# A change to a kernel

A Trainium2 kernel in raw Bass. Each change is traced through the code before it is run; then its result is given, and at the end why.

## The inputs

The reference program's inputs, by name, type and shape:

~~~text
x: float32 [8, 512, 320]
ctx_2048: float32 [8, 1601, 512]
fside_Bx4x4_0: float32 [8, 4, 4]
L0_xattn_w_q: float32 [320, 320]
L0_xattn_w_k: float32 [512, 320]
L0_xattn_w_v: float32 [512, 320]
L0_xattn_w_k_ip: float32 [512, 320]
L0_xattn_w_v_ip: float32 [512, 320]
L0_xattn_w_out: float32 [320, 320]
L0_xattn_b_out: float32 [320]
~~~

## The kernel

This version passes the check below. Parts that the changes do not touch are left out, as marked.

~~~python
import numpy as np
import concourse.bass as bass
from concourse import mybir
from contextlib import ExitStack
FP32 = mybir.dt.float32
BF16 = mybir.dt.bfloat16
ALU = mybir.AluOpType
ACT = mybir.ActivationFunctionType
AX = mybir.AxisListType
B, S, D, C = 8, 512, 320, 512
HEADS, DH = 20, 16
TOKENS = 1601
IPT = 8
TEXT = TOKENS - IPT
KEYS = 1600
GH = 4
NG = HEADS // GH
GR = GH * DH
CT = C // 128
QT = S // 128
FULL = KEYS // 128
TAIL = KEYS - FULL * 128
TAILV = TEXT - FULL * 128
KT = FULL + 1
HALF = KEYS // 2
CHUNK = HALF // 2
QHALF = S // 2
VW = DH + 1
PARTS = 3
K_BLOCKS = (0, 0, 0, 1, 1, 2)
Q_BLOCKS = (0, 1, 2, 0, 1, 0)
STACK = len(K_BLOCKS) * DH
ROWS = STACK + PARTS
SLOTS = (0, 1, 2, 3, 2)
EXPS = FULL * GH + GH // 2
UNITS = GH * QT * 2
SCALE = float(DH) ** -0.5
NEG = -10000.0
GRID_W, GRID_H = 32, 16
V_EARLY = 6
def work_plan(first, last):
    plan = {(0, 4): ("Q", 2), (0, 12): ("IP", 2), (1, 8): ("Q", 3), (1, 9): ("IP", 3),
            (2, 8): ("Q", 4), (2, 10): ("IP", 4), (2, 11): ("WA",), (2, 12): ("WB",),
            (4, 9): ("TA",), (4, 10): ("TB",)}
    plan.update({(0, t - 1): ("V", t) for t in range(V_EARLY, KT)})
    k_turns = {2: ((0, 0), (0, 1), (0, 2), (0, 3)), 3: ((1, 4), (1, 5), (1, 6), (1, 7)),
               4: ((1, 11), (1, 12), (2, 1), (2, 3))}
    if not first:
        plan.update({(1, t): ("OUT", t) for t in range(QT)})
    if not last:
        k_turns.update({5: ((3, 0), (3, 1), (3, 2), (3, 3)), 6: ((3, 6), (3, 7), (3, 8), (3, 9))})
        plan.update({(3, 4): ("Q", 5), (3, 5): ("IP", 5), (3, 11): ("Q", 6), (3, 12): ("IP", 6)})
        plan.update({(4, kt): ("V", t) for t, kt in enumerate((2, 4, 6, 8, 11, 12))})
    for group, turns in k_turns.items():
        plan.update({at: ("K", group, n // 2, n % 2) for n, at in enumerate(turns)})
    return plan
SPLITS = ((("K", 2, 0), ("K", 2, 1), ("Q", 2)), (("K", 3, 0), ("K", 3, 1), ("Q", 3), ("K", 4, 0)), (("K", 4, 1), ("Q", 4)),
          (("K", 5, 0), ("K", 5, 1), ("Q", 5), ("K", 6, 0), ("K", 6, 1), ("Q", 6)), ())
NEG_AT = 11
INVERT_AT = (2, 5, 2, 5, 2)
def work_order(first, last):
    plan, order = work_plan(first, last), {}
    for g in range(NG):
        for kt in range(KT):
            if kt == NEG_AT and not (last and g == NG - 1):
                order["NEG", g + 1] = len(order)
            piece = plan.get((g, kt))
            if piece is not None and (piece[0] != "K" or piece[3] == 0):
                order[piece[:3] if piece[0] == "K" else piece] = len(order)
    return order
PRO = [("KIP",), ("VIP",)] + [p for g in (0, 1) for p in (("K", g, 0), ("K", g, 1), ("Q", g), ("IP", g))]
PRO += [("V", t) for t in range(V_EARLY)] + [("NEG", 0)]
PRO_ORDER = {p: n for n, p in enumerate(PRO)}
FIRST_WORK = len(work_order(True, False))
LOOP_WORK = len(work_order(False, False))
UNITS_AT = ((3, 3, 3, 3, 3, 3, 3, 3, 3, 3, 2), (3, 3, 4, 3, 3, 3, 3, 3, 3, 2, 2), (3, 4, 3, 4, 3, 3, 3, 2, 3, 2, 2),
            (0, 0, 0, 4, 4, 4, 5, 4, 4, 4, 3), (3, 3, 3, 3, 3, 3, 3, 3, 3, 3, 2))
PLACES = ((0, 0, 0, 0), (1, 0, 0, 0), (1, 0, 1, 0), (1, 0, 1, 1), (1, 1, 1, 1), (1, 1, 1, 2))
LAST_PLACES = ((0, 0, 0, 0), (1, 0, 0, 0), (1, 1, 0, 0), (1, 1, 1, 0))
assert all(sum(u) == UNITS for u in UNITS_AT)
def units_at(g, kt):
    if kt >= len(UNITS_AT[g]):
        return PLACES[0]
    return (LAST_PLACES if kt == len(UNITS_AT[g]) - 1 else PLACES)[UNITS_AT[g][kt]]
def exps_of(kt):
    return range(GH) if kt < FULL else range(GH // 2)
def cross_attention(nc, x, x_t, ctx_t, ctx_ip_t, boxes, grid, own_rows, ident, w_q, w_k, w_v, w_k_ip, w_v_ip,
                    w_out, b_out, out):
    scratch_k = nc.dram_tensor("scratch_k", (NG, PARTS, GR, KEYS), BF16, kind="Internal").ap()
    scratch_q = nc.dram_tensor("scratch_q", (NG, PARTS, GR, S), BF16, kind="Internal").ap()
    scratch_r = nc.dram_tensor("scratch_r", (GH, S), FP32, kind="Internal").ap()
    ctx = ExitStack()
    with ctx:
        def sb(name, shape, dt=FP32):
            return ctx.enter_context(nc.sbuf_tensor(name, shape, dt))
        def sem(name):
            return ctx.enter_context(nc.semaphore(name))
        wq = sb("wq", [128, 3, D])
        wk = sb("wk", [128, CT, D])
        wv = sb("wv", [128, CT, D])
        wout = sb("wout", [128, 4, D])
        own = sb("own", [128, 8])
        ident_f = sb("ident_f", [128, 128])
        ident_b = sb("ident_b", [128, 128], BF16)
        grid_sb = sb("grid_sb", [128, 2, QT])
        box = sb("box", [128, B, 4, 4])
        inside = sb("inside", [128, B, QT, 4])
        cmp = sb("cmp", [128, B, QT, 4])
        outside = sb("outside", [128, B, QT])
        mask = sb("mask", [128, B, QT, IPT])
        ctxt = sb("ctxt", [128, CT, KEYS])
        xt = sb("xt", [128, 3, S])
        xres = sb("xres", [128, QT, D])
        k_parts = sb("k_parts", [128, PARTS, HALF], BF16)
        k_rest = sb("k_rest", [128, 2, CHUNK])
        q_full = sb("q_full", [128, QHALF])
        q_rest = sb("q_rest", [128, QHALF])
        q_parts = sb("q_parts", [128, PARTS, QHALF], BF16)
        k_stack = sb("k_stack", [128, 4, GH, KEYS], BF16)
        q_stack = sb("q_stack", [128, 4, GH, S], BF16)
        v_ones = sb("v_ones", [128, KT, HEADS * VW])
        probs = sb("probs", [128, 2, GH, S])
        probs_tail = sb("probs_tail", [128, GH // 2, S])
        half_max = sb("half_max", [128, UNITS])
        neg_max = sb("neg_max", [128, UNITS // 2])
        neg_rest = sb("neg_rest", [128, UNITS // 2])
        neg_parts = sb("neg_parts", [128, 8, UNITS // 2], BF16)
        neg_rows = sb("neg_rows", [PARTS * UNITS // 2, 128], BF16)
        zero = sb("zero", [128, 1])
        o_sum = sb("o_sum", [128, S])
        sums = sb("sums", [128, GH * S // 128])
        recips = sb("recips", [128, GH * S // 128])
        r_wide = sb("r_wide", [128, S])
        o_t = sb("o_t", [128, 4, S])
        out_sb = sb("out_sb", [128, 2, D])
        kip = sb("kip", [128, NG, B * IPT])
        vip = sb("vip", [128, 3, B * IPT])
        kip_own = sb("kip_own", [128, NG, 8, IPT])
        vip_own = sb("vip_own", [128, 3, 8, IPT])
        s_ip = sb("s_ip", [128, QT, HEADS * IPT])
        p_ip = sb("p_ip", [128, QT, HEADS * IPT])
        ip_max = sb("ip_max", [128, QT, HEADS])
        ip_sum = sb("ip_sum", [128, QT, HEADS])
        early = probs[:, :, :, :].rearrange("p a h n -> p (a h n)")
        wk_ip = early[:, 0:CT * D].rearrange("p (c n) -> p c n", c=CT)
        wv_ip = early[:, CT * D:2 * CT * D].rearrange("p (c n) -> p c n", c=CT)
        ctx_ip = early[:, 2 * CT * D:2 * CT * D + CT * B * IPT].rearrange("p (c n) -> p c n", c=CT)
        exp_bank = ctx.enter_context(nc.psum_tensor("exp_bank", [128, 2, 512], FP32))
        max_bank = ctx.enter_context(nc.psum_tensor("max_bank", [128, 4, 512], FP32))
        pv_bank = ctx.enter_context(nc.psum_tensor("pv_bank", [128, 512], FP32))
        work_bank = ctx.enter_context(nc.psum_tensor("work_bank", [128, 512], FP32))
        weights_ip_loaded = sem("weights_ip_loaded")
        weights_loaded = sem("weights_loaded")
        consts_loaded = sem("consts_loaded")
        ctx_loaded = sem("ctx_loaded")
        x_loaded = sem("x_loaded")
        residual_loaded = sem("residual_loaded")
        cleared = sem("cleared")
        mask_step = sem("mask_step")
        k_high = sem("k_high")
        k_mid = sem("k_mid")
        k_split = sem("k_split")
        k_stored = sem("k_stored")
        q_step = sem("q_step")
        q_stored = sem("q_stored")
        stack_loaded = [sem(f"stack_loaded{g}") for g in range(NG)]
        scores_ready = sem("scores_ready")
        probs_ready = sem("probs_ready")
        pv_done = sem("pv_done")
        max_scores = sem("max_scores")
        max_taken = sem("max_taken")
        neg_step = sem("neg_step")
        neg_loaded = sem("neg_loaded")
        o_read = sem("o_read")
        sums_loaded = sem("sums_loaded")
        recips_ready = sem("recips_ready")
        recips_stored = sem("recips_stored")
        r_wide_loaded = sem("r_wide_loaded")
        o_scaled = sem("o_scaled")
        o_packed = sem("o_packed")
        kip_ready = sem("kip_ready")
        vip_ready = sem("vip_ready")
        ip_step = sem("ip_step")
        ip_exp = sem("ip_exp")
        ip_exp_sum = sem("ip_exp_sum")
        ones_ready = sem("ones_ready")
        work_full = sem("work_full")
        work_empty = sem("work_empty")
        out_stored = [sem(f"out_stored{i}") for i in range(2)]
        def work_number(b, piece, first, last):
            local = work_order(first, last)[piece]
            if first:
                return len(PRO) + local
            return b * LOOP_WORK + (len(PRO) + FIRST_WORK - LOOP_WORK + local)
        def batches(eng, body):
            body(0, True, False)
            with eng.Fori(1, B - 1) as b:
                body(b, False, False)
            body(B - 1, False, True)
        block = ctx.enter_context(nc.Block())
        @block.sync
        def _(sp):
            def store_k(b, g):
                sp.wait_ge(k_split, (b * NG + g) * 2 + 2)
                for half in range(2):
                    sp.dma_start(scratch_k[g % NG, :, :, half * HALF:(half + 1) * HALF].rearrange("a r n -> r a n"),
                                 k_parts[half * GR:(half + 1) * GR, :, :]).then_inc(k_stored, 16)
            def store_q(b, g):
                sp.wait_ge(q_step, (b * NG + g) * 4 + 4)
                for half in range(2):
                    sp.dma_start(scratch_q[g % NG, :, :, half * QHALF:(half + 1) * QHALF].rearrange("a r n -> r a n"),
                                 q_parts[half * GR:(half + 1) * GR, :, :]).then_inc(q_stored, 16)
            def slot_free(b, g, early_batch):
                if g == 4:
                    sp.wait_ge(scores_ready, (b * NG + g - 1) * EXPS)
                elif g == 2:
                    if not early_batch:
                        sp.wait_ge(scores_ready, (b * NG + g - 2) * EXPS)
                elif not early_batch:
                    sp.wait_ge(scores_ready, (b * NG + g - NG + 1) * EXPS)
            def load_k(b, g):
                sp.wait_ge(k_stored, (b * NG + g + 1) * 32)
                for n, part in enumerate(K_BLOCKS):
                    sp.dma_start(k_stack[n * DH:(n + 1) * DH, SLOTS[g % NG], :, :],
                                 scratch_k[g % NG, part].rearrange("(h i) n -> i h n", i=DH))\
                      .then_inc(stack_loaded[g % NG], 16)
            def load_q(b, g):
                sp.wait_ge(q_stored, (b * NG + g + 1) * 32)
                for n, part in enumerate(Q_BLOCKS):
                    sp.dma_start(q_stack[n * DH:(n + 1) * DH, SLOTS[g % NG], :, :],
                                 scratch_q[g % NG, part].rearrange("(h i) n -> i h n", i=DH))\
                      .then_inc(stack_loaded[g % NG], 16)
            def stack_group(b, g, early_batch):
                store_k(b, g)
                slot_free(b, g, early_batch)
                load_k(b, g)
                store_q(b, g)
                load_q(b, g)
            def load_ctx(b):
                for c in range(CT):
                    sp.dma_start(ctxt[:, c, :], ctx_t[b, c * 128:(c + 1) * 128, :]).then_inc(ctx_loaded, 16)
            def load_x(b):
                sp.dma_start(xt[:, 0:2, :], x_t[b, 0:256, :].rearrange("(c p) n -> p c n", p=128)).then_inc(x_loaded, 16)
                sp.dma_start(xt[0:64, 2, :], x_t[b, 256:D, :]).then_inc(x_loaded, 16)
            def normalise(group_no, g, out_done):
                sp.wait_ge(o_read, group_no + 1)
                sp.dma_start(sums[:, :], o_sum[DH:128:32, :]).then_inc(sums_loaded, 16)
                sp.wait_ge(recips_ready, group_no + 1)
                sp.dma_start(scratch_r.rearrange("h (c n) -> (h c) n", n=GH * S // 128), recips[:, :])\
                  .then_inc(recips_stored, 16)
                sp.wait_ge(recips_stored, (group_no + 1) * 16)
                sp.dma_start(r_wide[:, :], scratch_r.unsqueeze(1).to_broadcast([GH, 32, S])).then_inc(r_wide_loaded, 16)
                sp.wait_ge(o_scaled, group_no + 1)
                if out_done is not None:
                    sp.wait_ge(work_full, out_done + 1)
                for h in range(GH):
                    row = (g % 2) * GR + h * DH
                    sp.dma_start(o_t[row:row + DH, g // 2, :], o_sum[h * 32:h * 32 + DH, :]).then_inc(o_packed, 16)
            def store_out(b, t, number):
                sp.wait_ge(work_empty, number + 1)
                sp.dma_start(out[b, t * 128:(t + 1) * 128, :], out_sb[:, t % 2, :]).then_inc(out_stored[t % 2], 16)
            sp.dma_start(ctx_ip, ctx_ip_t.rearrange("(c p) n -> p c n", p=128)).then_inc(weights_ip_loaded, 16)
            sp.dma_start(wk_ip, w_k_ip.rearrange("(c p) n -> p c n", p=128)).then_inc(weights_ip_loaded, 16)
            sp.dma_start(wv_ip, w_v_ip.rearrange("(c p) n -> p c n", p=128)).then_inc(weights_ip_loaded, 16)
            sp.dma_start(wk[:, :, :], w_k.rearrange("(c p) n -> p c n", p=128)).then_inc(weights_loaded, 16)
            load_ctx(0)
            load_x(0)
            sp.dma_start(wq[:, 0:2, :], w_q[0:256, :].rearrange("(c p) n -> p c n", p=128)).then_inc(weights_loaded, 16)
            sp.dma_start(wq[0:64, 2, :], w_q[256:D, :]).then_inc(weights_loaded, 16)
            sp.dma_start(wv[:, :, :], w_v.rearrange("(c p) n -> p c n", p=128)).then_inc(weights_loaded, 16)
            sp.dma_start(wout[:, 0:2, :], w_out[0:256, :].rearrange("(c p) n -> p c n", p=128)).then_inc(weights_loaded, 16)
            sp.dma_start(wout[0:64, 2, :], w_out[256:D, :]).then_inc(weights_loaded, 16)
            sp.dma_start(wout[96:97, 2, :], b_out.unsqueeze(0)).then_inc(weights_loaded, 16)
            stack_group(0, 0, True)
            stack_group(0, 1, True)
            def body(b, first, last):
                number = lambda piece: work_number(b, piece, first, last)
                for g in range(NG):
                    group_no = b * NG + g
                    if g == 0 and not first:
                        sp.dma_start(xres[:, :, :], x[b - 1].rearrange("(t p) d -> p t d", p=128))\
                          .then_inc(residual_loaded, 16)
                    if g == 3:
                        slot_free(b, 4, first)
                        load_k(b, 4)
                        load_q(b, 4)
                    if g == 1 and not first:
                        for t in range(QT):
                            store_out(b - 1, t, number(("OUT", t)))
                    if g or not first:
                        normalise(group_no - 1, (g - 1) % NG, number(("OUT", QT - 1)) if g == 1 and not first else None)
                    if g < 2:
                        stack_group(b, g + 2, first)
                    elif g == 2:
                        store_k(b, 4)
                        if not last:
                            sp.wait_ge(work_full, number(("K", 4, 1)) + 1)
                            load_ctx(b + 1)
                        store_q(b, 4)
                        if not last:
                            sp.wait_ge(work_full, number(("Q", 4)) + 1)
                            load_x(b + 1)
                    elif g == 3:
                        if not last:
                            stack_group(b, 5, False)
                            stack_group(b, 6, False)
            batches(sp, body)
            end = len(PRO) + FIRST_WORK + (B - 2) * LOOP_WORK + len(work_order(False, True))
            sp.dma_start(xres[:, :, :], x[B - 1].rearrange("(t p) d -> p t d", p=128)).then_inc(residual_loaded, 16)
            normalise(B * NG - 1, NG - 1, None)
            for t in range(QT):
                store_out(B - 1, t, end + t)
            for i in range(2):
                sp.wait_ge(out_stored[i], B * QT // 2 * 16)
        @block.tensor
        def _(pe):
            def bank_free(number):
                if number is not None:
                    pe.wait_ge(work_empty, number)
            def k_piece(g, c, ct_range, number):
                for ct in ct_range:
                    for half in range(2):
                        keys = half * HALF + c * CHUNK
                        last = nc.tensor.matmul(work_bank[half * GR:(half + 1) * GR, 0:CHUNK],
                                                wk[:, ct, (g % NG) * GR:(g % NG + 1) * GR], ctxt[:, ct, keys:keys + CHUNK],
                                                start=(ct == 0), stop=(ct == CT - 1))
                if ct_range[-1] == CT - 1:
                    last.then_inc(work_full, 1)
            def q_piece(g, number):
                for ct, rows in enumerate((128, 128, 64)):
                    for half in range(2):
                        last = nc.tensor.matmul(work_bank[half * GR:(half + 1) * GR, 0:QHALF],
                                                wq[0:rows, ct, (g % NG) * GR:(g % NG + 1) * GR],
                                                xt[0:rows, ct, half * QHALF:(half + 1) * QHALF],
                                                start=(ct == 0), stop=(ct == 2))
                last.then_inc(work_full, 1)
            def ip_piece(g, q_number, kip_count):
                pe.wait_ge(work_empty, q_number + 1)
                pe.wait_ge(kip_ready, kip_count)
                for n in range(2):
                    last = nc.tensor.matmul(work_bank[:, n * 64:(n + 1) * 64], q_full[:, n * 128:(n + 1) * 128],
                                            kip_own[:, g % NG, :, :].rearrange("p h t -> p (h t)"), start=True, stop=True)
                last.then_inc(work_full, 1)
            def v_piece(t):
                if t < FULL:
                    for ct in range(CT):
                        last = nc.tensor.matmul(work_bank[:, 0:D], ctxt[:, ct, t * 128:(t + 1) * 128], wv[:, ct, :],
                                                start=(ct == 0), stop=(ct == CT - 1))
                else:
                    for ct in range(CT):
                        for odd in range(2):
                            last = nc.tensor.matmul(work_bank[odd * TAIL:odd * TAIL + TAILV, 0:D],
                                                    ctxt[:, ct, FULL * 128:TEXT], wv[:, ct, :],
                                                    start=(ct == 0), stop=(ct == CT - 1))
                last.then_inc(work_full, 1)
            def out_piece(t):
                for k, rows in enumerate((128, 128, 97, 128)):
                    last = nc.tensor.matmul(work_bank[:, 0:D], o_t[0:rows, k, t * 128:(t + 1) * 128], wout[0:rows, k, :],
                                            start=(k == 0), stop=(k == 3))
                last.then_inc(work_full, 1)
            def negative_piece(group_no):
                pe.wait_ge(neg_step, group_no * 5 + 5)
                nc.tensor.transpose(work_bank[:, :].bitcast(BF16)[:, 0:128],
                                    neg_parts[:, :, :].rearrange("p a m -> p (a m)"), ident_b[:, :]).then_inc(work_full, 1)
            def work(b, piece, first, last, kt, g):
                number = lambda p: work_number(b, p, first, last)
                kind = piece[0]
                if kind == "K":
                    if piece[3] == 0:
                        pe.wait_ge(work_empty, number(piece[:3]))
                        if piece[1] == 5 and piece[2] == 0:
                            pe.wait_ge(ctx_loaded, (b + 2) * CT * 16)
                    k_piece(piece[1], piece[2], range(2) if piece[3] == 0 else range(2, CT), None)
                    return
                pe.wait_ge(work_empty, number(piece))
                if kind == "Q":
                    if piece[1] == 5:
                        pe.wait_ge(x_loaded, (b + 2) * 32)
                    q_piece(piece[1], None)
                elif kind == "IP":
                    ip_piece(piece[1], number(("Q", piece[1])), b + (2 if piece[1] >= NG else 1))
                elif kind == "V":
                    v_piece(piece[1])
                elif kind == "OUT":
                    if piece[1] == 0:
                        pe.wait_ge(o_packed, b * NG * 64)
                    out_piece(piece[1])
                elif kind == "WA":
                    pe.wait_ge(vip_ready, b + 1)
                    nc.tensor.matmul(work_bank[64:128, 0:D], vip_own[:, 1, :, :].rearrange("p h t -> p (h t)"),
                                     wout[:, 1, :], start=True, stop=True).then_inc(work_full, 1)
                elif kind == "WB":
                    nc.tensor.matmul(work_bank[0:64, 0:D], vip_own[:, 0, :, :].rearrange("p h t -> p (h t)"),
                                     wout[:, 0, :], start=True, stop=True)
                    nc.tensor.matmul(work_bank[64:96, 0:D], vip_own[0:64, 2, 0:GH, :].rearrange("p h t -> p (h t)"),
                                     wout[0:64, 2, :], start=True, stop=True).then_inc(work_full, 1)
                elif kind == "TA":
                    pe.wait_ge(ip_step, b * 5 + 5)
                    for t in range(QT):
                        last_mm = nc.tensor.transpose(work_bank[:, t * 128:(t + 1) * 128], p_ip[:, t, 0:128], ident_f[:, :])
                    last_mm.then_inc(work_full, 1)
                elif kind == "TB":
                    for t in range(QT):
                        last_mm = nc.tensor.transpose(work_bank[0:96, t * 128:(t + 1) * 128], p_ip[:, t, 64:160], ident_f[:, :])
                    last_mm.then_inc(work_full, 1)
            def max_unit(group_no, g, u, first_group):
                h, t, half = u // (2 * QT), u // 2 % QT, u % 2
                if not (first_group and u < 2):
                    pe.wait_ge(max_taken, group_no * UNITS + u - 1)
                slot = SLOTS[g % NG]
                for c in range(2):
                    keys = half * HALF + c * CHUNK
                    last = nc.tensor.matmul(max_bank[:, (u % 2) * 2 + c, 0:CHUNK],
                                            q_stack[0:STACK, slot, h, t * 128:(t + 1) * 128],
                                            k_stack[0:STACK, slot, h, keys:keys + CHUNK], start=True, stop=True)
                last.then_inc(max_scores, 1)
            def exp_tile(group_no, g, kt, j, first_group):
                n, slot = kt * GH + j, SLOTS[g]
                if not (first_group and n < 2):
                    pe.wait_ge(probs_ready, group_no * EXPS + n - 1)
                if kt < FULL:
# ... lines 422 to 430 left out
            def pv_tile(group_no, g, kt):
                pe.wait_ge(probs_ready, group_no * EXPS + kt * GH + len(exps_of(kt)))
                if kt == 0:
                    pe.wait_ge(o_read, group_no)
                for h in range(GH):
                    head = g * GH + h
                    p = probs[:, kt % 2, h, :] if kt < FULL else probs_tail[:, h // 2, :]
                    last = nc.tensor.matmul(pv_bank[h * 32:h * 32 + VW, :], v_ones[:, kt, head * VW:(head + 1) * VW], p,
                                            start=(kt == 0), stop=(kt == FULL))
                last.then_inc(pv_done, 1)
# ... lines 441 to 479 left out
            def body(b, first, last):
                plan = work_plan(first, last)
                for g in range(NG):
                    group_no = b * NG + g
                    units = iter(range(UNITS))
                    def next_units(n):
                        for _ in range(n):
                            u = next(units)
                            if u == 0:
                                nb = b + 1 if g < NG - 1 else b + 2
                                pe.wait_ge(stack_loaded[(g + 1) % NG], nb * 192)
                            max_unit(group_no + 1, g + 1, u, False)
                    pe.wait_ge(neg_loaded, (group_no + 1) * 16)
                    for kt in range(KT):
                        places = (0,) * 4 if last and g == NG - 1 else units_at(g, kt)
                        exp_tile(group_no, g, kt, 0, first and g == 0)
                        next_units(places[0])
                        exp_tile(group_no, g, kt, 1, first and g == 0)
                        if kt:
                            pv_tile(group_no, g, kt - 1)
                        elif g or not first:
                            pv_tile(group_no - 1, (g - 1) % NG, FULL)
                        next_units(places[1])
                        if kt == NEG_AT and not (last and g == NG - 1):
                            pe.wait_ge(work_empty, work_number(b, ("NEG", g + 1), first, last))
                            negative_piece(group_no + 1)
                        if kt < FULL:
                            exp_tile(group_no, g, kt, 2, first and g == 0)
                            next_units(places[2])
                            exp_tile(group_no, g, kt, 3, first and g == 0)
                        if (g, kt) in plan:
                            work(b, plan[g, kt], first, last, kt, g)
                        next_units(places[3])
            batches(pe, body)
            pv_tile(B * NG - 1, NG - 1, FULL)
            end = len(PRO) + FIRST_WORK + (B - 2) * LOOP_WORK + len(work_order(False, True))
            pe.wait_ge(o_packed, B * NG * 64)
            for t in range(QT):
# ... lines 518 to 520 left out
        def _(act):
            def copy(dst, src):
                return nc.scalar.activation(dst, src, ACT.Copy)
            def k_first_part(b, g, c, number):
                act.wait_ge(work_full, number + 1)
                if c == 0:
                    act.wait_ge(k_stored, (b * NG + g) * 32)
                copy(k_parts[:, 0, c * CHUNK:(c + 1) * CHUNK], work_bank[:, 0:CHUNK]).then_inc(k_high, 1)
            def q_copy(b, g, number):
                act.wait_ge(work_full, number + 1)
                act.wait_ge(q_step, (b * NG + g) * 4)
                copy(q_full[:, :], work_bank[:, 0:QHALF]).then_inc(work_empty, 1)
            def v_copy(b, t, number, reused):
                act.wait_ge(work_full, number + 1)
                if reused:
                    act.wait_ge(pv_done, (b * NG - 1) * KT + t + 1)
                v = v_ones[:, t, :].rearrange("p (h d) -> p h d", d=VW)
                w = work_bank[:, 0:D].rearrange("p (h d) -> p h d", d=DH)
                if t < FULL:
                    copy(v[:, :, 0:DH], w[:, :, :]).then_inc(work_empty, 1)
                else:
                    copy(v[0:TAILV, 0:HEADS:2, 0:DH], w[0:TAILV, 0:HEADS:2, :])
                    copy(v[TAIL:TAIL + TAILV, 1:HEADS:2, 0:DH], w[TAIL:TAIL + TAILV, 1:HEADS:2, :]).then_inc(work_empty, 1)
            def negative_copy(group_no, g, number, first_group):
                act.wait_ge(work_full, number + 1)
                if not first_group:
                    act.wait_ge(neg_loaded, group_no * 16)
                copy(neg_rows[:, :], work_bank[:, :].bitcast(BF16)[0:PARTS * UNITS // 2, 0:128]).then_inc(work_empty, 1)
                act.wait_ge(work_empty, number + 1)
                act.dma_start(q_stack[STACK:ROWS, SLOTS[g % NG], :, :], neg_rows[:, :]).then_inc(neg_loaded, 16)
# ... lines 551 to 563 left out
            def o_copy(group_no):
                act.wait_ge(pv_done, (group_no + 1) * KT)
                act.wait_ge(o_packed, group_no * 64)
                copy(o_sum[:, :], pv_bank[:, :]).then_inc(o_read, 1)
# ... lines 568 to 577 left out
            for t in range(V_EARLY):
                v_copy(0, t, PRO_ORDER["V", t], False)
            negative_copy(0, 0, PRO_ORDER["NEG", 0], True)
            def body(b, first, last):
                plan = work_plan(first, last)
                for g in range(NG):
                    group_no = b * NG + g
                    for kt in range(KT):
                        tiles = list(exps_of(kt))
                        for j in tiles[:2]:
                            exp_tile(group_no, kt, j, first and g == 0)
                        if kt == 0 and (g or not first):
                            o_copy(group_no - 1)
                        if kt == NEG_AT and not (last and g == NG - 1):
                            negative_copy(group_no + 1, g + 1, work_number(b, ("NEG", g + 1), first, last), False)
                        for j in tiles[2:]:
                            exp_tile(group_no, kt, j, first and g == 0)
                        if (g, kt) == (3, 1):
                            act.wait_ge(ip_step, b * 5 + 3)
                            nc.scalar.activation(s_ip[:, :, :], s_ip[:, :, :], ACT.Exp).then_inc(ip_exp, 1)
                        piece = plan.get((g, kt))
                        if piece is None:
                            continue
                        kind = piece[0]
                        if kind == "K":
                            if piece[3] == 1:
                                k_first_part(b, piece[1], piece[2], work_number(b, piece[:3], first, last))
                            continue
                        number = work_number(b, piece, first, last)
                        if kind == "Q":
                            q_copy(b, piece[1], number)
                        elif kind == "V":
                            if piece[1] >= V_EARLY:
                                v_copy(b, piece[1], number, not first)
                            else:
                                v_copy(b + 1, piece[1], number, True)
                        elif kind == "WA":
                            act.wait_ge(work_full, number + 1)
                            copy(wout[64:128, 3, :], work_bank[64:128, 0:D]).then_inc(work_empty, 1)
                        elif kind == "WB":
                            act.wait_ge(work_full, number + 1)
                            copy(wout[0:64, 3, :], work_bank[0:64, 0:D])
                            copy(wout[64:96, 2, :], work_bank[64:96, 0:D]).then_inc(work_empty, 1)
                        elif kind == "TA":
                            act.wait_ge(work_full, number + 1)
                            copy(o_t[:, 3, :], work_bank[:, :]).then_inc(work_empty, 1)
                        elif kind == "TB":
                            act.wait_ge(work_full, number + 1)
                            copy(o_t[64:96, 2, :], work_bank[64:96, :]).then_inc(work_empty, 1)
# ... lines 627 to 629 left out
        def _(dve):
            def k_remainder(b, g, c, number, reused=True):
                dve.wait_ge(k_high, (b * NG + g) * 2 + c + 1)
                if reused:
                    dve.wait_ge(k_split, (b * NG + g) * 2 + c - 1)
                nc.vector.tensor_tensor(k_rest[:, c, :], work_bank[:, 0:CHUNK], k_parts[:, 0, c * CHUNK:(c + 1) * CHUNK],
                                        ALU.subtract).then_inc(work_empty, 1)
            def ip_scale(g, number):
                dve.wait_ge(work_full, number + 1)
                src = work_bank[:, 0:128].rearrange("p (n f m) -> p n f m", n=2, f=2)
                for half in range(2):
                    last = nc.vector.tensor_scalar(
                        s_ip[:, half * 2:half * 2 + 2, (g % NG) * 32:(g % NG + 1) * 32], src[:, :, half, :], SCALE, None, ALU.mult)
                last.then_inc(work_empty, 1)
            def take_max(group_no, u):
                dve.wait_ge(max_scores, group_no * UNITS + u + 1)
                nc.vector.reduce_max(half_max[:, u:u + 1], max_bank[:, (u % 2) * 2:(u % 2) * 2 + 2, 0:CHUNK], AX.XY)\
                  .then_inc(max_taken, 1)
# ... lines 648 to 660 left out
            def invert_sums(group_no):
                dve.wait_ge(sums_loaded, (group_no + 1) * 16)
                dve.wait_ge(recips_stored, group_no * 16)
                nc.vector.reciprocal(recips[:, :], sums[:, :]).then_inc(recips_ready, 1)
            def ip_softmax_1(b, number):
                scores = s_ip[:, :, :].rearrange("p q (h t) -> p q h t", t=IPT)
                m = mask[:, bass.ds(b, 1), :, :].rearrange("p o q t -> p (o q) t")
                dve.wait_ge(work_empty, number + 1)
                nc.vector.tensor_tensor(scores, scores, m.unsqueeze(2).to_broadcast([128, QT, HEADS, IPT]), ALU.add)\
                  .then_inc(ip_step, 1)
                dve.wait_ge(ip_step, b * 5 + 1)
                nc.vector.reduce_max(ip_max[:, :, :], scores, AX.X).then_inc(ip_step, 1)
                dve.wait_ge(ip_step, b * 5 + 2)
                nc.vector.tensor_tensor(scores, scores, ip_max[:, :, :].unsqueeze(3).to_broadcast([128, QT, HEADS, IPT]),
                                        ALU.subtract).then_inc(ip_step, 1)
            def ip_softmax_2(b):
                scores = s_ip[:, :, :].rearrange("p q (h t) -> p q h t", t=IPT)
                dve.wait_ge(ip_exp, b + 1)
                nc.vector.reduce_sum(ip_sum[:, :, :], scores, AX.X).then_inc(ip_exp_sum, 1)
                dve.wait_ge(ip_exp_sum, b + 1)
                nc.vector.reciprocal(ip_max[:, :, :], ip_sum[:, :, :]).then_inc(ip_step, 1)
                dve.wait_ge(ip_step, b * 5 + 4)
                nc.vector.tensor_tensor(p_ip[:, :, :].rearrange("p q (h t) -> p q h t", t=IPT), scores,
                                        ip_max[:, :, :].unsqueeze(3).to_broadcast([128, QT, HEADS, IPT]), ALU.mult)\
                  .then_inc(ip_step, 1)
            def out_add(b, t, number):
                dve.wait_ge(work_full, number + 1)
                if t == 0:
                    dve.wait_ge(residual_loaded, b * 16)
                dve.wait_ge(out_stored[t % 2], ((b - 1) * 2 + t // 2) * 16)
                nc.vector.tensor_tensor(out_sb[:, t % 2, :], work_bank[:, 0:D], xres[:, t, :], ALU.add)\
                  .then_inc(work_empty, 1)
# ... lines 693 to 710 left out
                step += 1
                dve.wait_ge(mask_step, step)
                if n:
                    nc.vector.tensor_tensor(inside[:, :, :, :], inside[:, :, :, :], cmp[:, :, :, :], ALU.mult)\
                      .then_inc(mask_step, 1)
                    step += 1
                    dve.wait_ge(mask_step, step)
            nc.vector.tensor_scalar(mask[:, :, :, IPT // 2:IPT], inside[:, :, :, :], -NEG, NEG, ALU.mult, ALU.add)\
              .then_inc(mask_step, 1)
            nc.vector.reduce_max(outside[:, :, :], inside[:, :, :, :], AX.X).then_inc(mask_step, 1)
            dve.wait_ge(mask_step, step + 2)
            nc.vector.tensor_scalar(mask[:, :, :, 0:IPT // 2], outside[:, :, :].unsqueeze(3).to_broadcast([128, B, QT, 4]),
                                    NEG, None, ALU.mult).then_inc(mask_step, 1)
            dve.wait_ge(mask_step, step + 3)
            for g in range(2):
                for c in range(2):
                    k_remainder(0, g, c, PRO_ORDER["K", g, c], g > 0)
                ip_scale(g, PRO_ORDER["IP", g])
            for u in range(UNITS):
                take_max(0, u)
            negative_parts(0)
            def body(b, first, last):
                plan = work_plan(first, last)
                for g in range(NG):
                    group_no = b * NG + g
                    units = iter(range(UNITS))
                    for kt in range(KT):
                        places = (0,) * 4 if last and g == NG - 1 else units_at(g, kt)
                        for _ in range(sum(places)):
                            u = next(units)
                            take_max(group_no + 1, u)
                            if u == UNITS - 1:
                                negative_parts(group_no + 1)
                        piece = plan.get((g, kt))
                        if kt == INVERT_AT[g] and (g or not first):
                            invert_sums(group_no - 1)
                        if piece is not None and (piece[0] != "K" or piece[3] == 1):
                            number = work_number(b, piece[:3] if piece[0] == "K" else piece, first, last)
                            if piece[0] == "K":
                                k_remainder(b, piece[1], piece[2], number)
                            elif piece[0] == "IP":
                                ip_scale(piece[1], number)
                            elif piece[0] == "OUT":
                                out_add(b, piece[1], number)
                        if (g, kt) == (3, 0):
                            ip_softmax_1(b, work_number(b, ("IP", 4), first, last))
                        if (g, kt) == (3, 2):
                            ip_softmax_2(b)
            batches(dve, body)
            end = len(PRO) + FIRST_WORK + (B - 2) * LOOP_WORK + len(work_order(False, True))
            invert_sums(B * NG - 1)
            for t in range(QT):
                out_add(B, t, end + t)
        @block.gpsimd
        def _(pool):
            def split_k(b, g, c, number):
                pool.wait_ge(work_empty, number + 1)
                part = k_parts[:, :, c * CHUNK:(c + 1) * CHUNK]
                nc.gpsimd.tensor_tensor(part[:, 1, :], k_rest[:, c, :], zero[:, :].to_broadcast([128, CHUNK]), ALU.add).then_inc(k_mid, 1)
                pool.wait_ge(k_mid, (b * NG + g) * 2 + c + 1)
                nc.gpsimd.tensor_tensor(part[:, 2, :], k_rest[:, c, :], part[:, 1, :], ALU.subtract).then_inc(k_split, 1)
            def split_q(b, g, number):
                done = (b * NG + g) * 4
                pool.wait_ge(work_empty, number + 1)
                pool.wait_ge(q_stored, (b * NG + g) * 32)
                nc.gpsimd.tensor_tensor(q_parts[:, 0, :], q_full[:, :], zero[:, :].to_broadcast([128, QHALF]), ALU.add).then_inc(q_step, 1)
                pool.wait_ge(q_step, done + 1)
                nc.gpsimd.tensor_tensor(q_rest[:, :], q_full[:, :], q_parts[:, 0, :], ALU.subtract).then_inc(q_step, 1)
                pool.wait_ge(q_step, done + 2)
                nc.gpsimd.tensor_tensor(q_parts[:, 1, :], q_rest[:, :], zero[:, :].to_broadcast([128, QHALF]), ALU.add).then_inc(q_step, 1)
                pool.wait_ge(q_step, done + 3)
                nc.gpsimd.tensor_tensor(q_parts[:, 2, :], q_rest[:, :], q_parts[:, 1, :], ALU.subtract).then_inc(q_step, 1)
            def own_k(b):
                src = kip[:, :, bass.ds(b * IPT, IPT)].unsqueeze(2).to_broadcast([128, NG, 8, IPT])
                nc.gpsimd.tensor_tensor(kip_own[:, :, :, :], src,
                                        own[:, :].unsqueeze(1).unsqueeze(3).to_broadcast([128, NG, 8, IPT]), ALU.mult)\
                  .then_inc(kip_ready, 1)
            def own_v(b):
                src = vip[:, :, bass.ds(b * IPT, IPT)]
                nc.gpsimd.tensor_tensor(vip_own[:, 0:2, :, :], src[:, 0:2, :].unsqueeze(2).to_broadcast([128, 2, 8, IPT]),
                                        own[:, :].unsqueeze(1).unsqueeze(3).to_broadcast([128, 2, 8, IPT]), ALU.mult)
                nc.gpsimd.tensor_tensor(vip_own[0:64, 2, 0:GH, :], src[0:64, 2, :].unsqueeze(1).to_broadcast([64, GH, IPT]),
                                        own[0:64, 0:GH].unsqueeze(2).to_broadcast([64, GH, IPT]), ALU.mult).then_inc(vip_ready, 1)
            def scale_o(group_no):
                pool.wait_ge(r_wide_loaded, (group_no + 1) * 16)
                nc.gpsimd.tensor_tensor(o_sum[:, :], o_sum[:, :], r_wide[:, :], ALU.mult).then_inc(o_scaled, 1)
            pool.dma_start(own[:, :], own_rows).then_inc(consts_loaded, 16)
            pool.dma_start(ident_f[:, :], ident).then_inc(consts_loaded, 16)
            pool.dma_start(grid_sb[:, :, :], grid).then_inc(consts_loaded, 16)
            pool.dma_start(box[:, :, :, :].rearrange("p b m k -> p (b m k)"),
                           boxes.rearrange("b m k -> (b m k)").partition_broadcast(128)).then_inc(consts_loaded, 16)
            pool.wait_ge(consts_loaded, 64)
            pool.wait_ge(cleared, 8)
            pool.wait_ge(work_empty, 2)
            own_k(0)
            for g in range(2):
                for c in range(2):
                    split_k(0, g, c, PRO_ORDER["K", g, c])
                split_q(0, g, PRO_ORDER["Q", g])
            pool.wait_ge(q_step, 8)
            nc.gpsimd.memset(k_stack[STACK:ROWS, :, :, :], 1.0).then_inc(ones_ready, 1)
            pool.wait_ge(ones_ready, 1)
            def body(b, first, last):
                number = lambda piece: work_number(b, piece, first, last)
                for g in range(NG):
                    if g or not first:
                        scale_o(b * NG + g - 1)
                    for piece in SPLITS[g] if g < 3 or not last else ():
                        if piece[0] == "K":
                            split_k(b, piece[1], piece[2], number(piece))
                        else:
                            split_q(b, piece[1], number(piece))
                    if g == 1:
                        own_v(b)
                    if g == 2 and not last:
                        pool.wait_ge(work_full, number(("IP", 4)) + 1)
                        own_k(b + 1)
            batches(pool, body)
            scale_o(B * NG - 1)
def kernel(x, ctx_2048, fside_Bx4x4_0, L0_xattn_w_q, L0_xattn_w_k, L0_xattn_w_v, L0_xattn_w_k_ip, L0_xattn_w_v_ip,
           L0_xattn_w_out, L0_xattn_b_out):
    import concourse.bacc as bacc
    from concourse.bass_utils import run_bass_kernel_spmd
    x, ctx = np.asarray(x), np.asarray(ctx_2048)
    text = np.concatenate([ctx[:, :TEXT], ctx[:, :KEYS - TEXT]], axis=1)
    q = np.arange(S)
    step_x = (np.arange(GRID_W, dtype=np.float32) / np.float32(GRID_W - 1)).astype(np.float32)
    step_y = (np.arange(GRID_H, dtype=np.float32) / np.float32(GRID_H - 1)).astype(np.float32)
    places = np.stack([step_x[q % GRID_W], step_y[q // GRID_W]])
    arrays = {
        "x": x,
        "x_t": x.transpose(0, 2, 1),
        "ctx_t": text.transpose(0, 2, 1),
        "ctx_ip_t": ctx[:, TEXT:].transpose(2, 0, 1).reshape(C, B * IPT),
        "boxes": np.asarray(fside_Bx4x4_0),
        "grid": places.reshape(2, QT, 128).transpose(2, 0, 1),
        "own_rows": (np.arange(128)[:, None] // DH == np.arange(8)[None, :]).astype(np.float32),
        "ident": np.eye(128, dtype=np.float32),
        "w_q": L0_xattn_w_q, "w_k": L0_xattn_w_k, "w_v": L0_xattn_w_v, "w_k_ip": L0_xattn_w_k_ip,
        "w_v_ip": L0_xattn_w_v_ip, "w_out": L0_xattn_w_out, "b_out": L0_xattn_b_out,
    }
    nc = bacc.Bacc("TRN2", target_bir_lowering=False, num_devices=1)
    feeds, args = {}, []
    for name, a in arrays.items():
        a = np.ascontiguousarray(a)
        feeds[f"in_{name}"] = a
        args.append(nc.dram_tensor(f"in_{name}", a.shape, mybir.dt.from_np(a.dtype), kind="ExternalInput").ap())
    out = nc.dram_tensor("out", (B, S, D), FP32, kind="ExternalOutput").ap()
    cross_attention(nc, *args, out)
    r = run_bass_kernel_spmd(nc, [feeds], core_ids=[0])
    return r.results[0]["out"]
~~~

## The check

Each version is built for the chip and then run in the instruction-level simulator with its race detector on. The run must end, and the outputs must be finite and agree with the reference within bounds. A version can fail by a data race, a semaphore race, a deadlock, NaN or inf, wrong values, a read of memory that it has not written, or a refusal by the build. The simulator fills memory that was never written with NaN and refuses most reads of bytes that still belong to an earlier tile.

## Change 1, to the kernel above

~~~diff
--- before.py
+++ after.py
@@ -39,22 +39,22 @@
 GRID_W, GRID_H = 32, 16
 V_EARLY = 6
 def work_plan(first, last):
-    plan = {(0, 4): ("Q", 2), (0, 12): ("IP", 2), (1, 8): ("Q", 3), (1, 9): ("IP", 3),
-            (2, 8): ("Q", 4), (2, 10): ("IP", 4), (2, 11): ("WA",), (2, 12): ("WB",),
+    plan = {(0, 4): ("Q", 2), (0, 12): ("IP", 2), (1, 9): ("Q", 3), (1, 11): ("IP", 3),
+            (2, 9): ("Q", 4), (2, 11): ("IP", 4), (2, 5): ("WA",), (2, 7): ("WB",),
             (4, 9): ("TA",), (4, 10): ("TB",)}
     plan.update({(0, t - 1): ("V", t) for t in range(V_EARLY, KT)})
     k_turns = {2: ((0, 0), (0, 1), (0, 2), (0, 3)), 3: ((1, 4), (1, 5), (1, 6), (1, 7)),
-               4: ((1, 11), (1, 12), (2, 1), (2, 3))}
+               4: ((2, 0), (2, 1), (2, 2), (2, 3))}
     if not first:
         plan.update({(1, t): ("OUT", t) for t in range(QT)})
     if not last:
-        k_turns.update({5: ((3, 0), (3, 1), (3, 2), (3, 3)), 6: ((3, 6), (3, 7), (3, 8), (3, 9))})
-        plan.update({(3, 4): ("Q", 5), (3, 5): ("IP", 5), (3, 11): ("Q", 6), (3, 12): ("IP", 6)})
+        k_turns.update({5: ((3, 0), (3, 2), (3, 3), (3, 4)), 6: ((3, 7), (3, 8), (3, 9), (3, 10))})
+        plan.update({(3, 5): ("Q", 5), (3, 6): ("IP", 5), (3, 11): ("Q", 6), (3, 12): ("IP", 6)})
         plan.update({(4, kt): ("V", t) for t, kt in enumerate((2, 4, 6, 8, 11, 12))})
     for group, turns in k_turns.items():
         plan.update({at: ("K", group, n // 2, n % 2) for n, at in enumerate(turns)})
     return plan
-SPLITS = ((("K", 2, 0), ("K", 2, 1), ("Q", 2)), (("K", 3, 0), ("K", 3, 1), ("Q", 3), ("K", 4, 0)), (("K", 4, 1), ("Q", 4)),
+SPLITS = ((("K", 2, 0), ("K", 2, 1), ("Q", 2)), (("K", 3, 0), ("K", 3, 1), ("Q", 3)), (("K", 4, 0), ("K", 4, 1), ("Q", 4)),
           (("K", 5, 0), ("K", 5, 1), ("Q", 5), ("K", 6, 0), ("K", 6, 1), ("Q", 6)), ())
 NEG_AT = 11
 INVERT_AT = (2, 5, 2, 5, 2)
@@ -75,7 +75,7 @@
 LOOP_WORK = len(work_order(False, False))
 UNITS_AT = ((3, 3, 3, 3, 3, 3, 3, 3, 3, 3, 2), (3, 3, 4, 3, 3, 3, 3, 3, 3, 2, 2), (3, 4, 3, 4, 3, 3, 3, 2, 3, 2, 2),
             (0, 0, 0, 4, 4, 4, 5, 4, 4, 4, 3), (3, 3, 3, 3, 3, 3, 3, 3, 3, 3, 2))
-PLACES = ((0, 0, 0, 0), (1, 0, 0, 0), (1, 0, 1, 0), (1, 0, 1, 1), (1, 1, 1, 1), (1, 1, 1, 2))
+PLACES = ((0, 0, 0, 0), (1, 0, 0, 0), (1, 0, 1, 0), (1, 1, 1, 0), (1, 1, 1, 1), (1, 1, 1, 2))
 LAST_PLACES = ((0, 0, 0, 0), (1, 0, 0, 0), (1, 1, 0, 0), (1, 1, 1, 0))
 assert all(sum(u) == UNITS for u in UNITS_AT)
 def units_at(g, kt):
@@ -284,6 +284,8 @@
                         slot_free(b, 4, first)
                         load_k(b, 4)
                         load_q(b, 4)
+                        if not last:
+                            store_k(b, 5)
                     if g == 1 and not first:
                         for t in range(QT):
                             store_out(b - 1, t, number(("OUT", t)))
@@ -302,7 +304,10 @@
                             load_x(b + 1)
                     elif g == 3:
                         if not last:
-                            stack_group(b, 5, False)
+                            slot_free(b, 5, False)
+                            load_k(b, 5)
+                            store_q(b, 5)
+                            load_q(b, 5)
                             stack_group(b, 6, False)
             batches(sp, body)
             end = len(PRO) + FIRST_WORK + (B - 2) * LOOP_WORK + len(work_order(False, True))
~~~

### Trace

1. The diff, hunk by hunk.
   - `work_plan`: Q3, IP3, Q4, IP4, WA, WB, Q5, IP5, most K4 and K5 turns and all K6 turns move. This renumbers `work_full`/`work_empty` pieces over `work_bank`.
   - `SPLITS`: ("K", 4, 0) moves from Pool's group 1 list to its group 2 list. This touches `k_rest`, `k_parts`, `k_mid` and `k_split`.
   - `PLACES[3]`: (1,0,1,1) becomes (1,1,1,0). This touches `max_bank`, `max_scores` and `max_taken` only by position.
   - Sync, first `g == 3` block: adds `store_k(b, 5)` after `load_q(b, 4)`. It waits on `k_split`, reads `k_parts`, writes `scratch_k[0]` and increments `k_stored`.
   - Sync, last `g == 3` branch: `stack_group(b, 5, False)` is spelled out without `store_k`.

2. Do two plan entries now share a turn?
   - Group 1: OUT at 0-3, K3 at 4-7, Q3 at 9, IP3 at 11.
   - Group 2: K4 at 0-3, WA 5, WB 7, Q4 9, IP4 11.
   - Group 3: K5 at 0, 2, 3, 4, Q5 5, IP5 6, K6 at 7-10, Q6 11, IP6 12.
   - Group 4: V at 2, 4, 6, 8, 11, 12, TA 9, TB 10.

   No key repeats, so no piece is lost.

3. Does another piece enter `work_bank` between the two halves of a K chunk? K5 chunk 0 is issued at (3,0) and (3,2), with nothing planned at (3,1), and NEG comes at 11. `max_unit`, `pv_tile` and the scores use other PSUM tensors as far as the printed lines show. The Trainium skill's PSUM page says that a `first_mm` matmul clears the bits of its bank by quadrant; no such matmul enters this bank in between. Closed.

4. IP3 and IP4 now share kt 11 with NEG. `work_order` numbers NEG before the plan piece. The PE body issues `negative_piece` before `work`, and ACT runs `negative_copy` before its own piece. IP waits `work_empty` at its own number, so NEG has been copied out. `q_full` is still that of Q3 or Q4, since the next Q's matmuls follow IP on the PE and `q_copy` waits their `work_full`. Consistent.

5. WA and WB move to (2,5) and (2,7). WA waits `vip_ready, b + 1`. `own_v(b)` is issued by Pool at the end of its group 1, after Q3's split, so the increment does not depend on group 2. ACT writes `wout[64:128, 3, :]` after WA's `work_full`, and the OUT matmuls of (1,0)-(1,3) that read `wout` came earlier on the PE, where matmuls complete in program order. Closed.

6. Can moving ("K", 4, 0) behind `scale_o(1)` on Pool stall anything? In batch 0, `scale_o(1)` waits `r_wide_loaded >= 32`. Sync's `normalise(1)` at g = 2 comes before `store_k(b, 4)`. It needs `invert_sums(1)`, at DVE turn (2,2). Before that, DVE does K4 chunk 0 at (2,1), which needs `k_high` from ACT and `k_split >= 7`, which is group 3's chunk 0. ACT needs `k_stored >= 128`, that is groups 0-3 stored; `stack_group(b, 3, ...)` at sync g = 1 supplies it. None of these needs a K4 split, so `scale_o(1)` proceeds and the K4 splits follow, bringing `k_split` to 10. Closed.

7. `PLACES[3]`: does moving the third unit earlier upset DVE? DVE takes the units of a turn in the same order u = 0, 1, ..., and the PE waits `max_taken` two units back. The sum is still 3, and the assertion on `UNITS_AT` is unaffected.

8. Sync, the new `store_k(b, 5)`, batch 0, g = 3. The printed order is now: `slot_free(b, 4, first)`, `load_k(b, 4)`, `load_q(b, 4)`, `store_k(b, 5)`, and only then `normalise(group_no - 1, ...)`, which is `normalise(2)`. `store_k` begins with `sp.wait_ge(k_split, (b * NG + g) * 2 + 2)`, that is (0 + 5) * 2 + 2 = 12. Groups 0-4 give 10. Where do counts 11 and 12 come from?

9. `k_split` is incremented only by `split_k` on Pool. K5's two splits stand in `SPLITS[3]`. Pool's body at g = 3 runs first `if g or not first: scale_o(b * NG + g - 1)`, that is `scale_o(2)`, then the `SPLITS[3]` loop. `scale_o(2)` does `pool.wait_ge(r_wide_loaded, 48)`.

10. Who raises `r_wide_loaded` to 48? Its only printed increment is the DMA in `normalise`, 16 per group. `normalise(0)` at g = 1 and `normalise(1)` at g = 2 give 32. The third comes from `normalise(2)`, which sync issues after `store_k(b, 5)`. Sync is held at `k_split >= 12` with the value 10, while Pool is held at `r_wide_loaded >= 48` with the value 32.

11. Could something outside break the ring? Pool's stream is in program order and has no path around `scale_o(2)`. Sync likewise cannot pass its wait. The guard `if not last` is true for b = 0, since `body(0, True, False)` is called. DVE's `invert_sums(2)` at (3,5) does not help, since it needs `sums_loaded >= 48`, also from `normalise(2)`. So the ring holds on every schedule. In the earlier order, `normalise(2)` stood before `stack_group(b, 5, False)`, which let `scale_o(2)` go first.

12. Remaining places. The last hunk leaves `load_k(b, 5)` with its wait `k_stored >= (b*NG+6)*32`, and `store_q`/`load_q` unchanged, so each store is issued once. `negative_parts` and `exp_tile` are partly left out, but none of the printed waits in the ring depends on them.

13. Weighing: the moved plan, the unit places and the early WA/WB close. The early store forms a two-queue cycle in batch 0, group 3: sync waits for K5's splits, and Pool waits for `normalise(2)`, which sync has queued behind that wait. No race or wrong value is seen earlier. The forecast is a deadlock in the first batch.

Verdict before the run: it deadlocks (chance of passing: 2 in 100).

### Result

The version deadlocked.

~~~text
DeadlockException: Deadlock detected!
simulate(): machine quiescent with 17 timeline(s) still parked — deadlock:
  Core 0: SP waits for PL, PL waits for SP.
  The program has branches, so an instruction said to be still to come may never run.
  Core 0: SP is stuck at I-200 (DMACopy, kernel.py:206): k_split (Sem110) is 10 and must be >= 12. PL I-11500 (TensorTensor, kernel.py:776) would add 1,
~~~

## Trying a fix

Steps 8 to 10 found it: SP holds at `k_split` 10, needing 12, and PL I-11500 is the first missing K5 increment; the second falls in the message's cut part. With the early store kept, K5's splits must precede `scale_o(2)`. Reordering Pool supplies that and keeps the early store.

~~~diff
--- before.py
+++ after.py
@@ -56,5 +56,5 @@
     return plan
 SPLITS = ((("K", 2, 0), ("K", 2, 1), ("Q", 2)), (("K", 3, 0), ("K", 3, 1), ("Q", 3)), (("K", 4, 0), ("K", 4, 1), ("Q", 4)),
-          (("K", 5, 0), ("K", 5, 1), ("Q", 5), ("K", 6, 0), ("K", 6, 1), ("Q", 6)), ())
+          (("Q", 5), ("K", 6, 0), ("K", 6, 1), ("Q", 6)), ())
 NEG_AT = 11
 INVERT_AT = (2, 5, 2, 5, 2)
@@ -831,4 +831,6 @@
                         pool.wait_ge(work_full, number(("IP", 4)) + 1)
                         own_k(b + 1)
+                        for c in range(2):
+                            split_k(b, 5, c, number(("K", 5, c)))
             batches(pool, body)
             scale_o(B * NG - 1)
~~~

K5's splits need the PE, ACT and DVE turns up to (3,4), all before `invert_sums(2)` at (3,5); ACT's `k_stored` wait of 160 is met by K4's store. Thus `k_split` reaches 12 without `normalise(2)`, which then frees `scale_o(2)`. The split count and order stay the same. The risk is a later cycle, since `normalise(2)` now waits for K5, or a hidden fault of the moved plan; neither shows in the printed waits. Chance of passing: 89 in 100.

The patched version passed the check.

The run confirms that the ring is gone and no other fault shows in the check; the patched version was not run on a chip. The patch cures the fault and keeps the early store. It gives up the place of `scale_o(2)` ahead of K5's splits, save in the last batch. That the second missing increment is in the message is a guess; the code supports it by K5's two `split_k` calls. The claim that the turns up to (3,4) run without `normalise(2)` also passes through left-out lines of `exp_tile`; for those only the passing run speaks.

## Why change 1 failed

The deciding rule comes from the code: each queue runs its waits in program order, so no wait may depend on work queued behind it through another engine. Before the change, `normalise(2)` stood ahead of `stack_group(b, 5, False)` and protected K5's store. A chip would hang too (not run); the Trainium skill's page on debugging hangs names unsatisfiable semaphore waits as a cause.

The trace in hindsight. Steps 8 to 11 decided it, and they hold. The counts of step 6 (`k_split >= 7`, `k_stored >= 128`) also recompute. Steps 8 to 11 rested on no left-out lines: `exp_tile` and `negative_parts` are outside the ring. Step 3 closed only as far as the printed lines show, since part of `exp_tile` is left out. The patched version keeps the moved plan, `PLACES` and the K4 move in `SPLITS`, which supports the closures in steps 2 to 7 as far as the check goes.

To carry over. When a wait is moved ahead of other work on one queue, find the engine that raises its semaphore and check that nothing that engine must do first needs the work now queued behind the wait.
